# A change to a kernel

A Trainium2 kernel in Tile for eight cores. Each change is traced through the code before it is run; then its result is given, and at the end why.

## The inputs

From the reference program:

~~~python
kernel_name = 'mk_seq_preln_d1_jaxref_r4_7b0c52'
~~~

The reference program's inputs, by name, type and shape, before any split over the cores:

~~~text
L0_attn_x: bfloat16 [2, 2048, 256]
L0_attn_Wq: bfloat16 [256, 256]
L0_attn_Wk: bfloat16 [256, 256]
L0_attn_Wv: bfloat16 [256, 256]
L0_attn_Wb: bfloat16 [256, 4]
L0_attn_conv_q: bfloat16 [256, 1, 4]
L0_attn_conv_k: bfloat16 [256, 1, 4]
L0_attn_conv_v: bfloat16 [256, 1, 4]
L0_attn_g: bfloat16 [64]
L0_attn_Wo: bfloat16 [256, 256]
L0_ffn_centroids: bfloat16 [8, 256]
L0_ffn_routing_bias: bfloat16 [8]
L0_ffn_Wfc_r: bfloat16 [8, 1024, 256]
L0_ffn_Wproj_r: bfloat16 [8, 256, 1024]
L0_ffn_Wfc_sh: bfloat16 [2, 1024, 256]
L0_ffn_Wproj_sh: bfloat16 [2, 256, 1024]
~~~

## The kernel

This version passes the check below. Parts that the changes do not touch are left out, as marked.

~~~python
import numpy as np
import ml_dtypes
import concourse.bass as bass
from concourse import mybir
from concourse.libnrt import PhysicalAddress
from concourse.replica_groups import get_dma_mask_from_physical, logical_to_physical_core_id
AF = mybir.ActivationFunctionType
ALU = mybir.AluOpType
AX = mybir.AxisListType
BF = mybir.dt.bfloat16
F32 = mybir.dt.float32
GROUPS = [list(range(8))]
def input_shard_spec():
    c8 = ("core_a", "core_b", "hbm")
    return {
        "L0_ffn_Wfc_r": (c8, None, None),
        "L0_ffn_Wproj_r": (c8, None, None),
        "L0_ffn_Wfc_sh": ("core_a", ("core_b", "hbm"), None),
        "L0_ffn_Wproj_sh": ("core_a", None, ("core_b", "hbm")),
    }
def _consts():
    i = np.arange(128)
    I, J = i[:, None], i[None, :]
    b64 = (I // 64) == (J // 64)
    c = {}
    c["ident"] = np.eye(128)
    c["head"] = b64.astype(float)
    c["ones"] = np.ones((128, 128))
    hi = float(np.float32(ml_dtypes.bfloat16(64e-5)))
    c["he_hi"] = b64 * hi
    c["he_lo"] = b64 * (64e-5 - hi)
    low = ((I // 64) == (J // 64)) & (J < I)
    m8 = ((I // 8) == (J // 8)) & (J < I)
    c["nl8"] = -(m8.astype(float))
    c["nu8"] = -(m8.T.astype(float))
    c["off8t"] = -((low & ((I // 16) == (J // 16)) & ((I // 8) != (J // 8))).T.astype(float))
    c["off16"] = -((low & ((I // 16) != (J // 16))).astype(float))
    c["idm2"] = -2 * np.eye(128)
    c["tri"] = (I < J).astype(float)
    c["iota1"] = np.tile(np.arange(1, 65), (128, 1))
    c["iota65"] = np.tile(np.arange(65, 129), (128, 1))
    c["io8"] = np.tile(np.arange(8), (128, 4))
    c["sel4"] = np.stack([(i == r) for r in (0, 1, 64, 65)], 1).astype(float)
    c["chunk2"] = np.stack([(i // 64 == r) for r in (0, 1)], 1).astype(float)
    off = {}
    cols = []
    pos = 0
    for k, v in c.items():
        off[k] = (pos, v.shape[1])
        cols.append(v)
        pos += v.shape[1]
    return np.concatenate(cols, 1).astype(ml_dtypes.bfloat16), off
def _percore():
    t = np.zeros((8, 128, 48), np.float32)
    for r in range(8):
        b, s = r // 4, r % 4
        for q in range(8):
            m = 1.0 if (q // 4 == b and q < r) else 0.0
            t[r, :, 16 + q] = m if q else 0.0
            t[r, :, 24 + q] = m
            t[r, :, 32 + q] = (1.0 - m) if q else 0.0
        t[r, :, 8] = 1.0 if s > 0 else 0.0
        t[r, :, 40] = 1.0
        t[r, :, 41] = 1.0 if b == 1 else 0.0
        t[r, :, 42] = -3.0
    return t.reshape(8 * 128, 48)
def kernel(tc, ins, outs):
# ... lines 68 to 71 left out
    pdram = nc.inline_tensor(_percore(), name="kpercore")
    pid = nc.sync.partition_id()
    with (
        tc.sbuf_pool(name="sb", bufs=1) as sb,
        tc.psum_pool(name="ps", bufs=8) as pp,
    ):
        _n = [0]
        TAGS = {"ksq": "s1", "Ysb": "s1", "xn": "s2", "Pk": "s2", "diag": "s3", "lr0": "s3", "qkvT": "s4", "lr1": "s4"}
        KEEP = ("x", "pc", "cst", "idt", "xf", "xfb", "xfT", "cent", "rb", "mv2", "rs2", "s_pj", "ob", "acc", "g_sh", "g_fc0", "g_fc1", "g_pj0", "g_pj1")
        at_cm = tc.sbuf_pool(name="at", bufs=1)
        at = at_cm.__enter__()
        def T(shape, dt=BF, name="t"):
            _n[0] += 1
            return (sb if name in KEEP else at).tile(shape, dt, name=f"{name}_{_n[0]}", tag=TAGS.get(name, f"{name}_{_n[0]}"))
        def P(shape, dt=F32):
            _n[0] += 1
            return pp.tile(shape, dt, name=f"ps_{_n[0]}", tag="b")
        def H(shape, dt=F32):
            _n[0] += 1
            return pp.tile(shape, dt, name=f"ph_{_n[0]}", tag="b")
        E = mybir.EngineType
# ... lines 93 to 95 left out
        nc.gpsimd.memset(wsrc[:], 0.0)
        mv = T([128, 5, 2], F32, "mv")
        nc.gpsimd.memset(mv[:], 1.0)
        eps = T([128, 1], F32, "eps")
        nc.gpsimd.memset(eps[:], 1e-5)
        z0 = T([128, 1], F32, "z0")
        nc.gpsimd.memset(z0[:], 0.0)
        x_sb = T([128, 4, 256], BF, "x")
        idt = T([128, 128], BF, "idt")
# ... lines 105 to 118 left out
        def ld_cw(i, q):
            q.dma_start(out=cw_b[:, i], in_=ins["L0_attn_conv_" + "qkv"[i]][:, :, :].rearrange("(k p) o j -> p k (o j)", p=128))
        def ld_w(i, q):
            q.dma_start(out=wqkv[:, i], in_=ins["L0_attn_W" + "qkv"[i]][:, :].rearrange("(k p) c -> p k c", p=128))
# ... lines 123 to 125 left out
        for hf in range(2):
            nc.sync.dma_start(out=x_sb[:, 2 * hf:2 * hf + 2],
                              in_=x[bass.ds(pid * 512 + 256 * hf, 256), :].rearrange("(t p) d -> p t d", p=128))
        nc.sync.dma_start(out=xh[:], in_=x[bass.ds((pid * 512 + 4093) % 4096, 3), :])
        ld_cw(2, nc.gpsimd)
        ld_cw(0, nc.gpsimd)
        ld_w(2, nc.sync)
        nc.sync.dma_start(out=pc[:], in_=pdram[:, :][bass.ds(pid * 128, 128), :])
        ld_w(0, nc.sync)
        nc.sync.dma_start(out=fs_n[:], in_=ins["L0_ffn_Wfc_sh"][0].rearrange("(t p) d -> p t d", p=128))
        nc.sync.dma_start(out=ps_n[:], in_=ins["L0_ffn_Wproj_sh"][0].rearrange("(t p) f -> p t f", p=128))
        nc.sync.dma_start(out=fr_n[:], in_=ins["L0_ffn_Wfc_r"][0].rearrange("(t p) d -> p t d", p=128))
        nc.sync.dma_start(out=cst[:, 128:], in_=cdram[:, 128:])
        nc.sync.dma_start(out=pr_n[:], in_=ins["L0_ffn_Wproj_r"][0].rearrange("(t p) f -> p t f", p=128))
        def C(k):
            o, w = coff[k]
            return cst[:, o:o + w]
        ident = idt[:]
        nc.scalar.preload_act_table_set("natural_log_exp_and_others")
        def warm(n, dep=None):
            wps = P([128, 512])
            for i in range(n):
                nc.tensor.matmul(wps[:], wsrc[:, 0:128], wsrc[:], start=True, stop=True)
        warm(16)
        def cp(eng, out, in_):
            if eng is nc.scalar:
                eng.copy(out, in_)
            else:
                eng.tensor_copy(out, in_)
        I32 = mybir.dt.int32
        def rsqrt(out, xin, n, np_=128, iters=2):
            y = T([128, n], F32, "nr_y")
            a = T([128, n], F32, "nr_a")
            t = T([128, n], F32, "nr_t")
            y, a, t = y[0:np_], a[0:np_], t[0:np_]
            V = nc.vector
            V.tensor_scalar(y.bitcast(I32), xin.bitcast(I32), 1, None, ALU.logical_shift_right)
            V.tensor_scalar(y.bitcast(I32), y.bitcast(I32), -1, 0x5F3759DF, ALU.mult, ALU.add)
            V.tensor_scalar(a, xin, -0.5, None, ALU.mult)
            for it in range(iters):
                V.tensor_tensor(t, y, y, ALU.mult)
                V.tensor_tensor(t, t, a, ALU.mult)
                V.scalar_tensor_tensor(out if it == iters - 1 else y, t, 1.5, y, ALU.add, ALU.mult)
        diag = T([128, 3, 2, 4, 128], BF, "diag")
        cw = T([128, 4], F32, "cw")
        nc.gpsimd.tensor_copy(cw[:], cw_b[:, 1, 0])
        for j in range(4):
            nc.scalar.activation(diag[:, 1, 0, j], ident, AF.Copy, scale=cw[:, j:j + 1])
        def diag_pool(i, ct):
            n = len(ct)
            nc.gpsimd.tensor_tensor(diag[:, i, ct[0]:ct[-1] + 1].rearrange("p a b c -> p (a b) c"),
                                    ident.unsqueeze(1).to_broadcast([128, 4 * n, 128]),
                                    cw_b[:, i, ct[0]:ct[-1] + 1].rearrange("p a b -> p (a b)").unsqueeze(2).to_broadcast([128, 4 * n, 128]),
                                    ALU.mult)
# ... lines 180 to 186 left out
        nc.gpsimd.dma_start(out=cent[:], in_=ins["L0_ffn_centroids"][:, :])
        nc.gpsimd.dma_start(out=rb_b[:], in_=ins["L0_ffn_routing_bias"][:].partition_broadcast(128))
        st = T([128, 5, 6], F32, "st")
        rs = T([128, 5], F32, "rs")
        xn = T([128, 4, 256], BF, "xn")
        xnh = T([3, 256], BF, "xnh")
        for t in range(4):
            nc.vector.bn_stats(st[:, t], x_sb[:, t])
            nc.vector.bn_aggr(mv[:, t], st[:, t])
        nc.vector.bn_stats(st[0:3, 4], xh[:])
        nc.vector.bn_aggr(mv[0:3, 4], st[0:3, 4])
        for sl, np_ in ((slice(0, 4), 128), (slice(4, 5), 3)):
            nc.scalar.activation(rs[0:np_, sl], mv[0:np_, sl, 1], AF.Ln, bias=eps[0:np_, 0:1])
            nc.scalar.activation(rs[0:np_, sl], rs[0:np_, sl], AF.Exp, scale=-0.5)
        tc.keep_in_program_order(nc.scalar.preload_act_table_set("silu_and_others"))
        xnT = T([128, 2, 516], BF, "xnT")
        pts = []
        for t in range(4):
            nc.vector.tensor_scalar(xn[:, t], x_sb[:, t], mv[:, t, 0:1], rs[:, t:t + 1], ALU.subtract, ALU.mult)
            pt = H([128, 2, 128], BF)
            pts.append(pt)
            for k in range(2):
                nc.tensor.transpose(pt[:, k], xn[:, t, k * 128:k * 128 + 128], ident)
        for t in range(4):
            cp(nc.vector if t < 3 else nc.scalar, xnT[:, :, 4 + 128 * t:132 + 128 * t], pts[t][:])
        nc.vector.tensor_tensor(rs[0:3, 4:5], rs[0:3, 4:5], pc[0:3, 8:9], ALU.mult)
        nc.vector.tensor_scalar(xnh[:], xh[:], mv[0:3, 4, 0:1], rs[0:3, 4:5], ALU.subtract, ALU.mult)
        s_sh = T([128, 2, 2, 256], BF, "s_sh")
        s_fc = T([128, 2, 1024], BF, "s_fc")
        s_pj = T([128, 8, 256], BF, "s_pj")
        def w_sh(eng):
            pt = P([128, 2, 256], BF)
            for k in range(2):
                for f in range(2):
                    nc.tensor.transpose(pt[:, k, f * 128:f * 128 + 128], fs_n[:, f, k * 128:k * 128 + 128], ident)
            cp(eng, s_sh[:, 0], pt[:])
            pt = P([128, 2, 256], BF)
            for f in range(2):
                for k in range(2):
                    nc.tensor.transpose(pt[:, f, k * 128:k * 128 + 128], ps_n[:, k, f * 128:f * 128 + 128], ident)
            cp(eng, s_sh[:, 1], pt[:])
        def w_fc(k, eng):
            for h in range(2):
                pt = P([128, 4, 128], BF)
                for f in range(4):
                    nc.tensor.transpose(pt[:, f], fr_n[:, 4 * h + f, k * 128:k * 128 + 128], ident)
                cp(eng, s_fc[:, k, h * 512:h * 512 + 512], pt[:].rearrange("p f c -> p (f c)"))
        def w_pj(h, eng):
            pt = P([128, 2, 256], BF)
            for f in range(2):
                for k in range(2):
                    nc.tensor.transpose(pt[:, f, k * 128:k * 128 + 128], pr_n[:, k, (2 * h + f) * 128:(2 * h + f) * 128 + 128], ident)
            cp(eng, s_pj[:, 2 * h:2 * h + 2], pt[:])
        g_sh = T([128, 8, 1024], BF, "g_sh")
        g_fc = [T([128, 8, 1024], BF, "g_fc%d" % k) for k in range(2)]
        g_pj = [T([128, 8, 1024], BF, "g_pj%d" % k) for k in range(2)]
        bc_list = [(g_sh, s_sh[:].rearrange("p a b c -> p (a b c)")),
                   (g_fc[0], s_fc[:, 0]), (g_fc[1], s_fc[:, 1]),
                   (g_pj[0], s_pj[:, 0:4].rearrange("p a b -> p (a b)")),
                   (g_pj[1], s_pj[:, 4:8].rearrange("p a b -> p (a b)"))]
        def gather(dst, src):
            with tc.collective(replica_groups=GROUPS, shared_outs=[dst[:]], sems=1) as cc:
                (recv,) = cc.sems
                inc = cc.remote_dma_broadcast_einops(dst[:], src, remote_sem=recv, repeat="R p f -> S p R f")
                cc.wait_inc(recv, 16, acquire=[dst[:]])
        qkvT = T([128, 3, 2, 516], BF, "qkvT")
        for i in (1, 2, 0):
            for ct in range(2):
# ... lines 255 to 258 left out
                if ct == 0:
                    nc.vector.tensor_copy(qkvT[:, i, ct, 4:516], pq[:])
                else:
                    nc.scalar.copy(qkvT[:, i, ct, 4:516], pq[:])
            if i == 2:
# ... lines 264 to 283 left out
        def h64(ap):
            return ap.rearrange("p t (h d) -> p (t h) d", h=4)
        def bc(ap, n):
            return ap.unsqueeze(2).to_broadcast([128, n, 64])
        def conv_tok(i, hf, dst):
            pk = P([128, 2, 256])
            for t2 in range(2):
                t = 2 * hf + t2
                for ct in range(2):
                    for j in range(4):
                        nc.tensor.matmul(pk[:, t2, ct * 128:ct * 128 + 128],
                                         qkvT[:, i, ct, t * 128 + j + 1:t * 128 + j + 129], diag[:, i, ct, j],
                                         start=(j == 0), stop=(j == 3))
            nc.scalar.activation(dst[:, 2 * hf:2 * hf + 2], pk[:], AF.Silu)
        for hf in (1, 0):
# ... lines 299 to 309 left out
        for hf in range(2):
            conv_tok(2, hf, vt)
        w_fc(0, nc.scalar)
        for ct in range(2):
# ... lines 314 to 333 left out
        def H2():
            return H([128, 2, 128])
        def sq(name):
            return [T([128, 2, 128], BF, name + str(s)) for s in range(2)]
        L8, L8T, G, o8T, o16 = sq("L8"), sq("L8T"), sq("G"), sq("o8T"), sq("o16")
        AA = []
# ... lines 340 to 369 left out
        def mm(out, terms):
            for t in range(2):
                for n, (l, r) in enumerate(terms):
                    lt = l[:, t] if len(l.shape) == 3 else l
                    rt = r[:, t] if len(r.shape) == 3 else r
                    nc.tensor.matmul(out[:, t], lt, rt, start=(n == 0), stop=(n == len(terms) - 1))
        def stage(d1, t1, d2=None, t2=None):
            for s in range(2):
                p1 = H2()
                mm(p1, t1(s))
                if d2 is None:
                    if s == 0:
                        nc.scalar.copy(d1[s][:], p1[:])
                    else:
                        nc.vector.tensor_copy(d1[s][:], p1[:])
                else:
                    nc.scalar.copy(d1[s][:], p1[:])
                    p2 = H2()
# ... lines 388 to 394 left out
        Y, Q4T = sq("Y"), sq("Q4T")
        stage(Q4T, lambda s: [(P2[s][:], P2T[s][:]), (ident, ident)], Y, lambda s: [(P2T[s][:], G[s][:]), (ident, G[s][:])])
        X, XT = sq("X8"), sq("X8T")
        stage(X, lambda s: [(Q4T[s][:], Y[s][:])], XT, lambda s: [(Y[s][:], Q4T[s][:])])
# ... lines 399 to 402 left out
        wo = T([128, 2, 256], BF, "wo")
        nc.vector.tensor_scalar(wo[:], wo_b[:], g32[:, 0:1], None, ALU.mult)
        Pm = sq("Pm")
        stage(Pm, lambda s: [(o8T[s][:], X[s][:])])
        D, DT = sq("D"), sq("DT")
        stage(DT, lambda s: [(Pm[s][:], XT[s][:]), (ident, XT[s][:])], D, lambda s: [(XT[s][:], Pm[s][:]), (ident, X[s][:])])
        N, NT = sq("N"), sq("NT")
        stage(N, lambda s: [(DT[s][:], o16[s][:])], NT, lambda s: [(o16[s][:], DT[s][:])])
        Q2T, Y2 = sq("Q2T"), sq("Y2")
        stage(Q2T, lambda s: [(N[s][:], NT[s][:]), (ident, ident)], Y2, lambda s: [(NT[s][:], D[s][:]), (ident, D[s][:])])
        Xf = sq("Xf")
        for s in range(2):
            p1 = H2()
            mm(p1, [(Q2T[s][:], Y2[s][:])])
            (nc.scalar.mul(Xf[s][:], p1[:], 3.0) if s == 0 else nc.vector.tensor_scalar(Xf[s][:], p1[:], 3.0, None, ALU.mult))
        Ysb = T([128, 4, 256], BF, "Ysb")
        Pk = T([128, 4, 256], BF, "Pk")
        Pv = T([128, 4, 256], BF, "Pv")
        pco = H([128, 2, 2, 8])
        pys = []
        for t in range(4):
            py = H([128, 256])
            nc.tensor.matmul(py[:], Xf[t // 2][:, t % 2], kn[:, t], start=True, stop=False)
            nc.tensor.matmul(py[:], C("idm2"), kn[:, t], start=False, stop=True)
            pys.append(py)
        for t in range(4):
            nc.scalar.copy(Ysb[:, t], pys[t][:])
            pv_eng = nc.gpsimd if t < 2 else nc.vector
            nc.vector.tensor_tensor(Pk[:, t], Ysb[:, t], kb[:, t], ALU.mult)
            pv_eng.tensor_tensor(Pv[:, t], Ysb[:, t], vb[:, t], ALU.mult)
        tc.keep_in_program_order(nc.scalar.preload_act_table_set("natural_log_exp_and_others"))
        for t in range(4):
            for ab, src in ((0, Pk), (1, Pv)):
                for ct in range(2):
                    nc.tensor.matmul(pco[:, ab, ct, 2 * t:2 * t + 2], src[:, t, ct * 128:ct * 128 + 128], C("chunk2"),
                                     start=True, stop=True)
        ca = T([128, 2, 8], F32, "ca")
        cb = T([128, 2, 8], F32, "cb")
        cAB = T([128, 2, 2, 9], F32, "cAB")
        cA, cB = cAB[:, 0], cAB[:, 1]
        zer = T([128, 8], F32, "zer")
        nc.gpsimd.memset(zer[:], 0.0)
        nc.gpsimd.memset(cA[:, :, 0:1], 1.0)
        nc.gpsimd.memset(cB[:, :, 0:1], 0.0)
        nc.vector.tensor_scalar(ca[:], pco[:, 0], -1.0, 1.0, ALU.mult, ALU.add)
        nc.vector.tensor_copy(cb[:], pco[:, 1])
        for ct in range(2):
            nc.vector.tensor_tensor_scan(cA[:, ct, 1:9], ca[:, ct], zer[:], 1.0, ALU.mult, ALU.add)
        for ct in range(2):
            nc.vector.tensor_tensor_scan(cB[:, ct, 1:9], ca[:, ct], cb[:, ct], 0.0, ALU.mult, ALU.add)
        exd = T([128, 8, 4], F32, "exd")
        with tc.collective(replica_groups=GROUPS, shared_outs=[exd[:]], sems=1) as cc:
            (recv,) = cc.sems
            inc = cc.remote_dma_broadcast_einops(exd[:], cAB[:].rearrange("p a c n -> p (a c) n")[:, :, 8], remote_sem=recv,
                                                 repeat="R p f -> S p R f")
            cc.wait_inc(recv, 16, acquire=[exd[:]])
        def spec(ap):
            return ap.rearrange("p k (n c) -> p k n c", c=64)[:, :, :, 0:2]
        pqs = H([128, 2, 16])
        for ct in range(2):
            nc.tensor.matmul(pqs[:, ct].rearrange("p (n c) -> p n c", c=2), C("head"),
                             qe[:, ct].rearrange("p (n c) -> p n c", c=64)[:, :, 0:2], start=True, stop=True)
        rqf = rq[:].rearrange("p k n c -> p (k n c)")
        nc.scalar.activation(rqf, pqs[:].rearrange("p k n -> p (k n)"), AF.Ln, bias=z0[:, 0:1], scale=1.0)
        nc.scalar.activation(rqf, rqf, AF.Exp, scale=-0.5)
        pvs = H([128, 2, 16])
        for ct in range(2):
            for t in range(4):
                nc.tensor.matmul(pvs[:, ct, 4 * t:4 * t + 4], vb[:, t, ct * 128:ct * 128 + 128], C("sel4"), start=True, stop=True)
        qn = T([128, 2, 8, 2], F32, "qn")
        nc.vector.tensor_tensor(qn[:], spec(qT[:]), rq[:], ALU.mult)
        sp = T([128, 2, 8, 3], BF, "sp")
        nc.vector.tensor_tensor(sp[:, :, :, 2:3], spec(kbT[:])[:, :, :, 1:2], spec(knT[:])[:, :, :, 0:1], ALU.mult)
        nc.vector.tensor_tensor(sp[:, :, :, 0:2], qn[:], spec(knT[:]), ALU.mult)
        pal = H([128, 24])
        for ct in range(2):
            nc.tensor.matmul(pal[:], C("ones"), sp[:, ct].rearrange("p n c -> p (n c)"), start=(ct == 0), stop=(ct == 1))
        wu = T([128, 2, 2, 8, 2], F32, "wu")
        nc.vector.tensor_copy(wu[:, 0], spec(kbT[:]))
# ... lines 482 to 487 left out
        nc.vector.tensor_tensor(tmp8[:], w4[:, :, :, 0], al[:, :, 2].unsqueeze(1).to_broadcast([128, 4, 8]), ALU.mult)
        nc.vector.tensor_tensor(w4[:, :, :, 1], w4[:, :, :, 1], tmp8[:], ALU.add)
        for i in range(2):
            nc.vector.tensor_tensor(wu[:, i], wu[:, i], al[:, :, 0:2].unsqueeze(1).to_broadcast([128, 2, 8, 2]), ALU.mult)
# ... lines 492 to 502 left out
        for a in range(2):
            nc.vector.tensor_tensor(fAB[:, a], ev[:, a], pc[:, 16 + 8 * a:24 + 8 * a].unsqueeze(1).to_broadcast([128, 2, 8]), ALU.mult)
        nc.vector.tensor_tensor(fAB[:, 0], fAB[:, 0], pc[:, 32:40].unsqueeze(1).to_broadcast([128, 2, 8]), ALU.add)
        sS = T([128, 2, 8], F32, "sS")
        Sd = T([128, 2, 8], F32, "Sd")
        nc.vector.tensor_tensor_scan(sS[:].rearrange("p c r -> p (c r)"), fAB[:, 0].rearrange("p c r -> p (c r)"),
                                     fAB[:, 1].rearrange("p c r -> p (c r)"), 0.0, ALU.mult, ALU.add)
        for ct in range(2):
            nc.vector.scalar_tensor_tensor(Sd[:, ct], cA[:, ct, 0:8], sS[:, ct, 7:8], cB[:, ct, 0:8], ALU.mult, ALU.add)
        ou = [T([128, 2, 256], BF, "ou%d" % i) for i in range(2)]
        osq = [T([128, 2, 256], BF, "osq%d" % i) for i in range(2)]
        oh = [T([128, 2, 256], BF, "oh%d" % i) for i in range(2)]
        lr = [T([128, 2, 256], F32, "lr%d" % i) for i in range(2)]
        lb = [T([128, 2, 256], BF, "lb%d" % i) for i in range(2)]
        x2p = []
        st2 = T([128, 4, 6], F32, "st2")
        mv2 = T([128, 4, 2], F32, "mv2")
        ve2 = T([128, 4], F32, "ve2")
        rs2 = T([128, 4], F32, "rs2")
        for hf in range(2):
            n4 = slice(4 * hf, 4 * hf + 4)
            nc.vector.tensor_tensor(ou[hf][:].rearrange("p k (n c) -> p k n c", c=64),
                                    qT[:, :, 256 * hf:256 * hf + 256].rearrange("p k (n c) -> p k n c", c=64),
                                    Sd[:, :, n4].unsqueeze(3).to_broadcast([128, 2, 4, 64]), ALU.mult)
            so = ou[hf][:].rearrange("p k (n c) -> p k n c", c=64)[:, :, :, 0:2]
            nc.vector.tensor_tensor(so, so, adds[:, :, n4], ALU.add)
            nc.vector.tensor_tensor(osq[hf][:], ou[hf][:], ou[hf][:], ALU.mult)
        for hf in range(2):
            pss = P([128, 2, 256])
            nc.tensor.matmul(pss[:], C("he_hi"), qe[:, :, 256 * hf:256 * hf + 256], start=True, stop=False)
            nc.tensor.matmul(pss[:], C("he_lo"), qe[:, :, 256 * hf:256 * hf + 256], start=False, stop=False)
            nc.tensor.matmul(pss[:], C("head"), osq[hf][:], start=False, stop=True)
            nc.scalar.activation(lr[hf][:], pss[:], AF.Ln, bias=z0[:, 0:1], scale=1.0 / 64)
            nc.scalar.activation(lb[hf][:], lr[hf][:], AF.Exp, scale=-0.5)
            nc.vector.tensor_tensor(oh[hf][:], ou[hf][:], lb[hf][:], ALU.mult)
        for hf in range(2):
            pw = P([128, 2, 256])
            x2p.append(pw)
            for t2 in range(2):
                t = 2 * hf + t2
                nc.tensor.matmul(pw[:, t2], ident, x_sb[:, t], start=True, stop=False)
                for ct in range(2):
                    nc.tensor.matmul(pw[:, t2], oh[hf][:, ct, t2 * 128:t2 * 128 + 128], wo[:, ct], start=False, stop=(ct == 1))
            h2 = slice(2 * hf, 2 * hf + 2)
            for t in (2 * hf, 2 * hf + 1):
                nc.vector.bn_stats(st2[:, t], pw[:, t % 2])
                nc.vector.bn_aggr(mv2[:, t], st2[:, t])
            nc.scalar.activation(rs2[:, h2], mv2[:, h2, 1], AF.Ln, bias=eps[:, 0:1])
            nc.scalar.activation(rs2[:, h2], rs2[:, h2], AF.Exp, scale=-0.5)
        tc.keep_in_program_order(nc.scalar.preload_act_table_set("gelu_and_others"))
        xf = T([128, 4, 256], F32, "xf")
        xfb = T([128, 4, 256], BF, "xfb")
        xfT = T([128, 2, 512], BF, "xfT")
        pts = [H([128, 2, 128], BF) for t in range(4)]
        def xfb_t(t):
            nc.vector.tensor_scalar(xfb[:, t], x2p[t // 2][:, t % 2], mv2[:, t, 0:1], rs2[:, t:t + 1], ALU.subtract, ALU.mult)
            for k in range(2):
                nc.tensor.transpose(pts[t][:, k], xfb[:, t, k * 128:k * 128 + 128], ident)
        def xfT_t(t):
            nc.vector.tensor_copy(xfT[:, :, 128 * t:128 * t + 128], pts[t][:])
        xfb_t(0)
        xfb_t(1)
        xfT_t(0)
        xfb_t(2)
        xfT_t(1)
        xfb_t(3)
        xfT_t(2)
        xfT_t(3)
        at_cm.__exit__(None, None, None)
        wk_cm = tc.sbuf_pool(name="wk", bufs=1, reuse_waits="tile")
        wk = wk_cm.__enter__()
        def W(shape, dt=BF, name="w", tag=None):
            _n[0] += 1
            return wk.tile(shape, dt, name=f"{name}_{_n[0]}", tag=tag or f"{name}_{_n[0]}")
        def fc_w(e, k, f):
            if e < 8:
                return g_fc[k][:, e, f * 128:f * 128 + 128]
            r = (e - 8) * 4 + f // 2
            return g_sh[:, r, k * 256 + (f % 2) * 128:k * 256 + (f % 2) * 128 + 128]
        def pj_w(e, f):
            if e < 8:
                return g_pj[f // 4][:, e, (f % 4) * 256:(f % 4) * 256 + 256]
            r = (e - 8) * 4 + f // 2
            return g_sh[:, r, 512 + (f % 2) * 256:512 + (f % 2) * 256 + 256]
        io8 = C("io8").rearrange("p (t e) -> p t e", t=4)
        hs = [W([128, 8, 512], BF, "hs%d" % i) for i in range(2)]
        def fc1_sh(i):
            for f in range(8):
                p1 = P([128, 512])
                for k in range(2):
                    nc.tensor.matmul(p1[:], fc_w(8 + i, k, f), xfT[:, k], start=(k == 0), stop=(k == 1))
                nc.scalar.activation(hs[i][:, f], p1[:], AF.Gelu)
        ya = []
        def fc2_sh(i, ts):
            for t in ts:
                if i == 0 and t % 2 == 0:
                    ya.append(P([128, 2, 256]))
                for f in range(8):
                    nc.tensor.matmul(ya[t // 2][:, t % 2], hs[i][:, f, t * 128:t * 128 + 128], pj_w(8 + i, f),
                                     start=(i == 0 and t % 2 == 0 and f == 0), stop=False)
        V = nc.vector
        xfl = W([128, 4, 256], BF, "xfl")
        xlT = W([128, 2, 512], BF, "xlT")
        cT = W([128, 2, 8], BF, "cT")
        for t in range(4):
            V.tensor_scalar(xf[:, t], x2p[t // 2][:, t % 2], mv2[:, t, 0:1], rs2[:, t:t + 1], ALU.subtract, ALU.mult)
            V.tensor_tensor(xfl[:, t], xf[:, t], xfb[:, t], ALU.subtract)
        acc = T([128, 4, 256], F32, "acc")
        for hf in range(2):
            V.tensor_tensor(acc[:, 2 * hf:2 * hf + 2], x2p[hf][:], xf[:, 2 * hf:2 * hf + 2], ALU.add)
        fc1_sh(0)
        pc8 = H([128, 2, 8], BF)
        for k in range(2):
            nc.tensor.transpose(pc8[:, k], cent[:, k * 128:k * 128 + 128], ident[0:8, 0:8])
        V.tensor_copy(cT[:], pc8[:])
        for t in range(4):
            pt = H([128, 2, 128], BF)
            for k in range(2):
                nc.tensor.transpose(pt[:, k], xfl[:, t, k * 128:k * 128 + 128], ident)
            V.tensor_copy(xlT[:, :, 128 * t:128 * t + 128], pt[:])
        pr = H([128, 4, 8])
        for t in range(4):
            for n, (a, k) in enumerate(((xfT, 0), (xfT, 1), (xlT, 0), (xlT, 1))):
                nc.tensor.matmul(pr[:, t], a[:, k, t * 128:t * 128 + 128], cT[:, k], start=(n == 0), stop=(n == 3))
        raw = W([128, 4, 8], F32, "raw")
        bal = W([128, 4, 8], F32, "bal")
        mx = W([128, 4, 8], F32, "mx")
        mi = W([128, 4, 8], mybir.dt.uint32, "mi")
        V.tensor_tensor(bal[:], pr[:], rb[:].unsqueeze(1).to_broadcast([128, 4, 8]), ALU.add)
        V.tensor_copy(raw[:], pr[:])
        for t in range(4):
# ... lines 634 to 646 left out
            nc.tensor.matmul(pk[:, 4 + t], C("ones"), sel[:, t], start=True, stop=True)
        rank = W([128, 4, 8], F32, "rank")
# ... lines 649 to 655 left out
        SW = [W([128, 8, 64], BF, "SW%d" % t) for t in range(4)]
        def onehot(out, t, io):
            V.tensor_tensor(out, io.unsqueeze(1).to_broadcast([128, 8, 64]),
                            rank[:, t].unsqueeze(2).to_broadcast([128, 8, 64]), ALU.is_equal)
# ... lines 660 to 665 left out
        V.reduce_sum(sg[:].rearrange("p j t -> p (j t)"), ohr[:].rearrange("p j t e -> p (j t) e"), axis=AX.X)
        nc.scalar.activation(sg[:], sg[:], AF.Tanh, scale=0.5)
        V.tensor_tensor(w2[:, 0], sg[:, 0], sg[:, 1], ALU.subtract)
        nc.scalar.activation(w2[:, 0], w2[:, 0], AF.Tanh, scale=0.25)
        V.tensor_scalar(w2[:, 1], w2[:, 0], -0.5, 0.5, ALU.mult, ALU.add)
        V.tensor_scalar(w2[:, 0], w2[:, 0], 0.5, 0.5, ALU.mult, ALU.add)
        V.tensor_tensor(ohr[:], oh2[:], w2[:].unsqueeze(3).to_broadcast([128, 2, 4, 8]), ALU.mult)
        wt = W([128, 4, 8], F32, "wt")
        V.tensor_tensor(wt[:], ohr[:, 0], ohr[:, 1], ALU.add)
        def weigh(eng, t):
            eng.tensor_tensor(SW[t][:], S1[t][:], wt[:, t].unsqueeze(2).to_broadcast([128, 8, 64]), ALU.mult)
# ... lines 677 to 679 left out
        fc2_sh(0, range(4))
        yT = [W([128, 2, 4, 2, 64], BF, "yT%d" % i) for i in range(2)]
        for i in range(2):
            nc.gpsimd.memset(yT[i][:], 0.0)
        _, ns = nc.values_load_multi_w_load_instructions(reg[0:1, 0:8], engines=[E.PE, E.DVE, E.Activation],
                                                         min_val=1, max_val=64)
        RR = []
        for eng, st_, m in ((nc.tensor, 64, 4), (nc.scalar, 64, 8), (nc.vector, 64, 8), (nc.vector, 128, 8)):
            rs_ = [eng.shape_register(i) for i in range(8)] if len(RR) < 3 else [eng.shape_register(8 + i) for i in range(8)]
            for g in range(2):
                eng.move_shape(rs_[4 * g:4 * g + 4], [[(1, ns[4 * g + i]), (st_, m)] for i in range(4)])
            RR.append(rs_)
        RP, RA, RV, RV2 = RR
        xgs, hes, Ps, ys = {}, {}, {}, {}
        def shp(ap, R, e):
            return ap if R is None else ap.shape_from_register(R[e])
        def pr_gather(p, S, pg):
            xgs[p] = W([128, 2, 2, 4, 64], BF, "xg", tag="xg%d" % (p % 2))
            for k in range(2):
                for t in range(4):
                    nc.tensor.matmul(pg[k][:, t], xfb[:, t, k * 128:k * 128 + 128], S[t][:, 2 * p:2 * p + 2],
                                     start=True, stop=True)
                cp(nc.scalar if k == 0 else V, xgs[p][:, k].rearrange("p e t c -> p t e c"), pg[k][:])
        def ex_fc1(e, p1s, dyn=True):
            hes[e] = W([128, 8, 4, 64], BF, "he", tag="he%d" % (e % 2))
            R, A = (RP, RA) if dyn else (None, None)
            for f2 in range(4):
                p1 = p1s(f2)
                for f in range(2):
                    for k in range(2):
                        nc.tensor.matmul(shp(p1[:, f], R, e), fc_w(e, k, 2 * f2 + f),
                                         shp(xgs[e // 2][:, k, e % 2], R, e), start=(k == 0), stop=(k == 1))
                nc.scalar.activation(shp(hes[e][:, 2 * f2:2 * f2 + 2].rearrange("p f t c -> p (f t) c"), A, e),
                                     shp(p1[:].rearrange("p f t c -> p (f t) c"), A, e), AF.Gelu)
        def ex_fc2(e, p2, dyn=True):
            R = RP if dyn else None
            for k in range(2):
                for f in range(8):
                    nc.tensor.matmul(shp(p2[:, k], R, e), pj_w(e, f)[:, k * 128:k * 128 + 128],
                                     shp(hes[e][:, f], R, e), start=(f == 0), stop=(f == 7))
            V.tensor_copy(shp(yT[(e // 2) % 2][:, :, :, e % 2].rearrange("p k t c -> p (k t) c"), RV2 if dyn else None, e),
                          shp(p2[:].rearrange("p k t c -> p (k t) c"), RV if dyn else None, e))
        def pr_P(p, S, pp_):
            for t in range(4):
                nc.tensor.transpose(pp_[:, t], S[t][:, 2 * p:2 * p + 2].rearrange("p e c -> p (e c)"), ident)
            Ps[p] = W([128, 4, 128], BF, "P", tag="P%d" % (p % 2))
            V.tensor_copy(Ps[p][:], pp_[:])
        def pr_ytr(p, py):
            ys[p] = W([128, 4, 256], BF, "y", tag="y%d" % (p % 2))
            for hf in range(2):
                for t in (2 * hf, 2 * hf + 1):
                    for k in range(2):
                        nc.tensor.transpose(py[:, t, k * 128:k * 128 + 128],
                                            yT[p % 2][:, k, t].rearrange("p e c -> p (e c)"), ident)
                cp(nc.scalar if hf == 0 else V, ys[p][:, 2 * hf:2 * hf + 2], py[:, 2 * hf:2 * hf + 2])
        def pr_scatter(p, dst, first=False):
            for t in range(4):
                nc.tensor.matmul(dst[t // 2][:, t % 2], Ps[p][:, t], ys[p][:, t], start=(first and t % 2 == 0),
                                 stop=(p == 3 and t % 2 == 1))
        def PG():
            return [P([128, 4, 2, 64]) for k in range(2)]
        def P1(f2):
            return P([128, 2, 4, 64])
        fc2_sh(1, range(0, 2))
        pr_gather(0, S1, PG())
        fc2_sh(1, range(2, 4))
        for e in range(8):
            p = e // 2
            ex_fc1(e, P1)
            if e % 2 == 0:
# ... lines 750 to 753 left out
                pr_P(p, SW, P([128, 4, 128], BF))
            else:
                if p:
                    pr_ytr(p - 1, P([128, 4, 256], BF))
# ... lines 758 to 763 left out
        big = nc.values_load(reg[0:1, 8:9], engines=[E.PE, E.Activation, E.DVE, E.Pool], min_val=0, max_val=128)
        with tc.If(big > 64):
            for t in range(4):
                onehot(S1[t][:], t, C("iota65"))
# ... lines 768 to 772 left out
            for p in range(4):
                pr_gather(p, S1, [q[:].rearrange("p f t c -> p (f t c)").rearrange("p (t e c) -> p t e c", t=4, e=2) for q in pa])
                for e in (2 * p, 2 * p + 1):
                    ex_fc1(e, lambda f2: pa[f2 % 2], dyn=False)
                    ex_fc2(e, pa[0], dyn=False)
                pr_P(p, SW, pc_)
                pr_ytr(p, pb)
                pr_scatter(p, yx, first=(p == 0))
            for hf in range(2):
                V.tensor_tensor(acc[:, 2 * hf:2 * hf + 2], yx[hf][:], acc[:, 2 * hf:2 * hf + 2], ALU.add)
        ob = T([128, 4, 256], BF, "ob")
        for hf in range(2):
            V.tensor_tensor(ob[:, 2 * hf:2 * hf + 2], ya[hf][:], acc[:, 2 * hf:2 * hf + 2], ALU.add)
        ms.__exit__(None, None, None)
        of = W([128, 8, 1024], BF, "of")
        ofl = outs[0][:, :, :].flatten_outer_dims().rearrange("(r t p) d -> p r t d", r=8, p=128)
        ofv = of[:].rearrange("p r (t d) -> p r t d", t=4)
        with tc.collective(replica_groups=GROUPS, shared_outs=[of[:]], sems=2) as cc:
            for arm in tc.SwitchCoreId([E.Pool, E.SP], n=128):
                base, rank = arm.logical - arm.logical % 8, arm.logical % 8
                def phys(r):
                    return logical_to_physical_core_id(base + r, arm.node_id_4)
                dst = PhysicalAddress.from_phys(phys(0), node_id=arm.node_id_4)
                if rank:
                    cc.remote_dma(of[:, rank], ob[:].rearrange("p t d -> p (t d)"), remote_sem=cc.sems[rank // 4], pid=dst.pnc,
                                  routing_id=dst.rid, dma_engine_mask=get_dma_mask_from_physical(phys(rank), phys(0)))
                else:
                    cc.wait_entry_barrier(synchronizes=[of[:]])
                    nc.sync.dma_start(out=ofl[:, 0], in_=ob[:])
                    for g, rs_ in enumerate((range(1, 4), range(4, 8))):
                        got = sum(get_dma_mask_from_physical(phys(r), phys(0)).bit_count() for r in rs_)
                        cc.wait_inc(cc.sems[g], got, acquire=[of[:, rs_[0]:rs_[-1] + 1]])
                        nc.sync.dma_start(out=ofl[:, rs_[0]:rs_[-1] + 1], in_=ofv[:, rs_[0]:rs_[-1] + 1])
        wk_cm.__exit__(None, None, None)
~~~

## The check

Each version is built for the chip and then run in the instruction-level simulator with its race detector on. The run must end, and the outputs must be finite and agree with the reference within bounds. A version can fail by a data race, a semaphore race, a deadlock, NaN or inf, wrong values, a read of memory that it has not written, or a refusal by the build. The simulator fills memory that was never written with NaN and refuses most reads of bytes that still belong to an earlier tile. Tile gives a tile its slot at its first write; tiles of one tag take their slots in the order in which the code first writes them, while other ready work may be reordered; a deadlock over slots is found when the kernel is built. The race detector takes semaphore waits and drains, with what follows from them, as order. Queue order serves between TensorE's matmuls and transposes, except in the row-tile case below; on another engine it does not order a compute instruction's write after an earlier compute instruction's read, whatever the distance. It also counts as data races, when nothing orders them, two engines on one PSUM bank and 32-partition quadrant, reads included; two matmuls from different row tiles of one tiling mode into one bank and quadrant; and two Pool instructions in which different Q7 cores both read or both write the same 16 partitions, the cores being counted from each operand's start partition. A wait on an engine's compute instruction covers its earlier compute instructions. Most reads of SBUF or PSUM bytes last written under another tensor's name are refused, padding included.

## Change 1, to the kernel above

~~~diff
--- before.py
+++ after.py
@@ -42,6 +42,8 @@
     c["io8"] = np.tile(np.arange(8), (128, 4))
     c["sel4"] = np.stack([(i == r) for r in (0, 1, 64, 65)], 1).astype(float)
     c["chunk2"] = np.stack([(i // 64 == r) for r in (0, 1)], 1).astype(float)
+    c["nchunk2"] = -c["chunk2"]
+    c["pini"] = np.tile(np.repeat([1.0, 0.0], 16)[None, :], (128, 1))
     off = {}
     cols = []
     pos = 0
@@ -141,7 +143,7 @@
             o, w = coff[k]
             return cst[:, o:o + w]
         ident = idt[:]
-        nc.scalar.preload_act_table_set("natural_log_exp_and_others")
+        nc.scalar.preload_act_table_set("abs_reciprocal_sqrt_and_small")
         def warm(n, dep=None):
             wps = P([128, 512])
             for i in range(n):
@@ -196,8 +198,7 @@
         nc.vector.bn_stats(st[0:3, 4], xh[:])
         nc.vector.bn_aggr(mv[0:3, 4], st[0:3, 4])
         for sl, np_ in ((slice(0, 4), 128), (slice(4, 5), 3)):
-            nc.scalar.activation(rs[0:np_, sl], mv[0:np_, sl, 1], AF.Ln, bias=eps[0:np_, 0:1])
-            nc.scalar.activation(rs[0:np_, sl], rs[0:np_, sl], AF.Exp, scale=-0.5)
+            nc.scalar.activation(rs[0:np_, sl], mv[0:np_, sl, 1], AF.Abs_reciprocal_sqrt, bias=eps[0:np_, 0:1])
         tc.keep_in_program_order(nc.scalar.preload_act_table_set("silu_and_others"))
         xnT = T([128, 2, 516], BF, "xnT")
         pts = []
@@ -430,26 +431,25 @@
             pv_eng = nc.gpsimd if t < 2 else nc.vector
             nc.vector.tensor_tensor(Pk[:, t], Ysb[:, t], kb[:, t], ALU.mult)
             pv_eng.tensor_tensor(Pv[:, t], Ysb[:, t], vb[:, t], ALU.mult)
-        tc.keep_in_program_order(nc.scalar.preload_act_table_set("natural_log_exp_and_others"))
+        tc.keep_in_program_order(nc.scalar.preload_act_table_set("abs_reciprocal_sqrt_and_small"))
+        nc.tensor.matmul(pco[:].rearrange("p a c n -> p (a c n)"), C("ones")[0:1], C("pini")[0:1], start=True, stop=False)
         for t in range(4):
             for ab, src in ((0, Pk), (1, Pv)):
                 for ct in range(2):
-                    nc.tensor.matmul(pco[:, ab, ct, 2 * t:2 * t + 2], src[:, t, ct * 128:ct * 128 + 128], C("chunk2"),
-                                     start=True, stop=True)
-        ca = T([128, 2, 8], F32, "ca")
-        cb = T([128, 2, 8], F32, "cb")
+                    nc.tensor.matmul(pco[:, ab, ct, 2 * t:2 * t + 2], src[:, t, ct * 128:ct * 128 + 128],
+                                     C("chunk2" if ab else "nchunk2"), start=False, stop=(t == 3 and ab == 1 and ct == 1))
         cAB = T([128, 2, 2, 9], F32, "cAB")
         cA, cB = cAB[:, 0], cAB[:, 1]
         zer = T([128, 8], F32, "zer")
         nc.gpsimd.memset(zer[:], 0.0)
         nc.gpsimd.memset(cA[:, :, 0:1], 1.0)
         nc.gpsimd.memset(cB[:, :, 0:1], 0.0)
-        nc.vector.tensor_scalar(ca[:], pco[:, 0], -1.0, 1.0, ALU.mult, ALU.add)
+        for ct in range(2):
+            nc.vector.tensor_tensor_scan(cA[:, ct, 1:9], pco[:, 0, ct], zer[:], 1.0, ALU.mult, ALU.add)
+        cb = T([128, 2, 8], F32, "cb")
         nc.vector.tensor_copy(cb[:], pco[:, 1])
         for ct in range(2):
-            nc.vector.tensor_tensor_scan(cA[:, ct, 1:9], ca[:, ct], zer[:], 1.0, ALU.mult, ALU.add)
-        for ct in range(2):
-            nc.vector.tensor_tensor_scan(cB[:, ct, 1:9], ca[:, ct], cb[:, ct], 0.0, ALU.mult, ALU.add)
+            nc.vector.tensor_tensor_scan(cB[:, ct, 1:9], pco[:, 0, ct], cb[:, ct], 0.0, ALU.mult, ALU.add)
         exd = T([128, 8, 4], F32, "exd")
         with tc.collective(replica_groups=GROUPS, shared_outs=[exd[:]], sems=1) as cc:
             (recv,) = cc.sems
@@ -463,8 +463,7 @@
             nc.tensor.matmul(pqs[:, ct].rearrange("p (n c) -> p n c", c=2), C("head"),
                              qe[:, ct].rearrange("p (n c) -> p n c", c=64)[:, :, 0:2], start=True, stop=True)
         rqf = rq[:].rearrange("p k n c -> p (k n c)")
-        nc.scalar.activation(rqf, pqs[:].rearrange("p k n -> p (k n)"), AF.Ln, bias=z0[:, 0:1], scale=1.0)
-        nc.scalar.activation(rqf, rqf, AF.Exp, scale=-0.5)
+        nc.scalar.activation(rqf, pqs[:].rearrange("p k n -> p (k n)"), AF.Abs_reciprocal_sqrt, bias=z0[:, 0:1], scale=1.0)
         pvs = H([128, 2, 16])
         for ct in range(2):
             for t in range(4):
@@ -512,13 +511,18 @@
         ou = [T([128, 2, 256], BF, "ou%d" % i) for i in range(2)]
         osq = [T([128, 2, 256], BF, "osq%d" % i) for i in range(2)]
         oh = [T([128, 2, 256], BF, "oh%d" % i) for i in range(2)]
-        lr = [T([128, 2, 256], F32, "lr%d" % i) for i in range(2)]
         lb = [T([128, 2, 256], BF, "lb%d" % i) for i in range(2)]
         x2p = []
         st2 = T([128, 4, 6], F32, "st2")
         mv2 = T([128, 4, 2], F32, "mv2")
         ve2 = T([128, 4], F32, "ve2")
         rs2 = T([128, 4], F32, "rs2")
+        nb2 = T([128, 4], F32, "nb2")
+        xfb = T([128, 4, 256], BF, "xfb")
+        def nbias(sl):
+            nc.vector.scalar_tensor_tensor(nb2[:, sl], mv2[:, sl, 0], -1.0, rs2[:, sl], ALU.mult, ALU.mult)
+        def xfb_act(t):
+            nc.scalar.activation(xfb[:, t], x2p[t // 2][:, t % 2], AF.Identity, bias=nb2[:, t:t + 1], scale=rs2[:, t:t + 1])
         for hf in range(2):
             n4 = slice(4 * hf, 4 * hf + 4)
             nc.vector.tensor_tensor(ou[hf][:].rearrange("p k (n c) -> p k n c", c=64),
@@ -532,8 +536,7 @@
             nc.tensor.matmul(pss[:], C("he_hi"), qe[:, :, 256 * hf:256 * hf + 256], start=True, stop=False)
             nc.tensor.matmul(pss[:], C("he_lo"), qe[:, :, 256 * hf:256 * hf + 256], start=False, stop=False)
             nc.tensor.matmul(pss[:], C("head"), osq[hf][:], start=False, stop=True)
-            nc.scalar.activation(lr[hf][:], pss[:], AF.Ln, bias=z0[:, 0:1], scale=1.0 / 64)
-            nc.scalar.activation(lb[hf][:], lr[hf][:], AF.Exp, scale=-0.5)
+            nc.scalar.activation(lb[hf][:], pss[:], AF.Abs_reciprocal_sqrt, bias=z0[:, 0:1], scale=1.0 / 64)
             nc.vector.tensor_tensor(oh[hf][:], ou[hf][:], lb[hf][:], ALU.mult)
         for hf in range(2):
             pw = P([128, 2, 256])
@@ -547,25 +550,26 @@
             for t in (2 * hf, 2 * hf + 1):
                 nc.vector.bn_stats(st2[:, t], pw[:, t % 2])
                 nc.vector.bn_aggr(mv2[:, t], st2[:, t])
-            nc.scalar.activation(rs2[:, h2], mv2[:, h2, 1], AF.Ln, bias=eps[:, 0:1])
-            nc.scalar.activation(rs2[:, h2], rs2[:, h2], AF.Exp, scale=-0.5)
-        tc.keep_in_program_order(nc.scalar.preload_act_table_set("gelu_and_others"))
+                if t == 2:
+                    nbias(slice(0, 2))
+                    xfb_act(0)
+            nc.scalar.activation(rs2[:, h2], mv2[:, h2, 1], AF.Abs_reciprocal_sqrt, bias=eps[:, 0:1])
         xf = T([128, 4, 256], F32, "xf")
-        xfb = T([128, 4, 256], BF, "xfb")
         xfT = T([128, 2, 512], BF, "xfT")
         pts = [H([128, 2, 128], BF) for t in range(4)]
-        def xfb_t(t):
+        def xfb_dve(t):
             nc.vector.tensor_scalar(xfb[:, t], x2p[t // 2][:, t % 2], mv2[:, t, 0:1], rs2[:, t:t + 1], ALU.subtract, ALU.mult)
+        def xfT_t(t):
             for k in range(2):
                 nc.tensor.transpose(pts[t][:, k], xfb[:, t, k * 128:k * 128 + 128], ident)
-        def xfT_t(t):
             nc.vector.tensor_copy(xfT[:, :, 128 * t:128 * t + 128], pts[t][:])
-        xfb_t(0)
-        xfb_t(1)
+        xfb_dve(1)
+        nbias(slice(2, 4))
+        xfb_act(2)
+        tc.keep_in_program_order(nc.scalar.preload_act_table_set("gelu_and_others"))
         xfT_t(0)
-        xfb_t(2)
+        xfb_dve(3)
         xfT_t(1)
-        xfb_t(3)
         xfT_t(2)
         xfT_t(3)
         at_cm.__exit__(None, None, None)
@@ -726,11 +730,10 @@
             V.tensor_copy(Ps[p][:], pp_[:])
         def pr_ytr(p, py):
             ys[p] = W([128, 4, 256], BF, "y", tag="y%d" % (p % 2))
+            for t in range(4):
+                for k in range(2):
+                    nc.tensor.transpose(py[:, t, k * 128:k * 128 + 128], yT[p % 2][:, k, t].rearrange("p e c -> p (e c)"), ident)
             for hf in range(2):
-                for t in (2 * hf, 2 * hf + 1):
-                    for k in range(2):
-                        nc.tensor.transpose(py[:, t, k * 128:k * 128 + 128],
-                                            yT[p % 2][:, k, t].rearrange("p e c -> p (e c)"), ident)
                 cp(nc.scalar if hf == 0 else V, ys[p][:, 2 * hf:2 * hf + 2], py[:, 2 * hf:2 * hf + 2])
         def pr_scatter(p, dst, first=False):
             for t in range(4):
@@ -787,20 +790,25 @@
         of = W([128, 8, 1024], BF, "of")
         ofl = outs[0][:, :, :].flatten_outer_dims().rearrange("(r t p) d -> p r t d", r=8, p=128)
         ofv = of[:].rearrange("p r (t d) -> p r t d", t=4)
-        with tc.collective(replica_groups=GROUPS, shared_outs=[of[:]], sems=2) as cc:
+        with tc.collective(replica_groups=GROUPS, shared_outs=[of[:]], sems=4) as cc:
             for arm in tc.SwitchCoreId([E.Pool, E.SP], n=128):
                 base, rank = arm.logical - arm.logical % 8, arm.logical % 8
                 def phys(r):
                     return logical_to_physical_core_id(base + r, arm.node_id_4)
                 dst = PhysicalAddress.from_phys(phys(0), node_id=arm.node_id_4)
-                if rank:
-                    cc.remote_dma(of[:, rank], ob[:].rearrange("p t d -> p (t d)"), remote_sem=cc.sems[rank // 4], pid=dst.pnc,
-                                  routing_id=dst.rid, dma_engine_mask=get_dma_mask_from_physical(phys(rank), phys(0)))
-                else:
+                for hf in range(2):
+                    hs_ = slice(512 * hf, 512 * hf + 512)
+                    if rank:
+                        cc.remote_dma(of[:, rank, hs_], ob[:, 2 * hf:2 * hf + 2].rearrange("p t d -> p (t d)"),
+                                      remote_sem=cc.sems[2 * hf + rank // 4], pid=dst.pnc, routing_id=dst.rid,
+                                      dma_engine_mask=get_dma_mask_from_physical(phys(rank), phys(0)))
+                if rank == 0:
                     cc.wait_entry_barrier(synchronizes=[of[:]])
                     nc.sync.dma_start(out=ofl[:, 0], in_=ob[:])
-                    for g, rs_ in enumerate((range(1, 4), range(4, 8))):
-                        got = sum(get_dma_mask_from_physical(phys(r), phys(0)).bit_count() for r in rs_)
-                        cc.wait_inc(cc.sems[g], got, acquire=[of[:, rs_[0]:rs_[-1] + 1]])
-                        nc.sync.dma_start(out=ofl[:, rs_[0]:rs_[-1] + 1], in_=ofv[:, rs_[0]:rs_[-1] + 1])
+                    for hf in range(2):
+                        for g, rs_ in enumerate((slice(1, 4), slice(4, 8))):
+                            got = sum(get_dma_mask_from_physical(phys(r), phys(0)).bit_count() for r in range(rs_.start, rs_.stop))
+                            cc.wait_inc(cc.sems[2 * hf + g], got, acquire=[of[:, rs_, 512 * hf:512 * hf + 512]])
+                            for t in (2 * hf, 2 * hf + 1):
+                                nc.sync.dma_start(out=ofl[:, rs_, t], in_=ofv[:, rs_, t])
         wk_cm.__exit__(None, None, None)
~~~

### Trace

1. The diff, hunk by hunk.
 - `_consts`: `nchunk2` (2 columns) and `pini` (32 columns) are appended to the bf16 table, after `chunk2`.
 - First preload: set name changes to `abs_reciprocal_sqrt_and_small`.
 - `rs`: Ln then Exp becomes one `AF.Abs_reciprocal_sqrt` with bias `eps`.
 - `pco`: an opening matmul over all 32 columns, 16 matmuls with `start=False`, `ca` gone, both scans read PSUM, `cb` allocated later.
 - `rq`: one activation from `pqs`.
 - `lr` removed; `nb2` added; `xfb` allocated earlier, with helpers `nbias` and `xfb_act`.
 - `lb`: one activation from `pss`.
 - Second norm: `rs2` in one activation, `xfb` split between ACT (t = 0, 2) and DVE (t = 1, 3), transposes moved into `xfT_t`, gelu preload moved.
 - `pr_ytr`: eight transposes first, then two copies.
 - Final collective: `sems=4`, two remote DMAs per sender, four waits, eight stores from `of`.

2. Constants. `np.repeat([1.0, 0.0], 16)` has 32 entries; `[None, :]` tiled by `(128, 1)` gives 128 by 32. The negated `chunk2` is 128 by 2. `coff` comes from the same loop that concatenates, so the old offsets stand. The load `cst[:, 128:] <- cdram[:, 128:]` runs to the end of both. The declarations of `cst` and `cdram` are left out. Growth is 34 columns, 68 bytes a partition.

3. Opening matmul of `pco`. lhsT is `C("ones")[0:1]`, [1,128]; rhs is `C("pini")[0:1]`, [1,32]. Both start at partition 0 and are bf16, K = 1, M = 128, N = 32. Flattening (a c n) of [2,2,8] puts ab = 0 in columns 0-15 and ab = 1 in 16-31. The product is thus 1.0 in the first sixteen columns and 0.0 in the rest, which is what `1 - sum` and `sum` need.

4. Is the accumulation sound? The Trainium skill's PSUM page says that a `first_mm` matmul clears the bits of the bank over the quadrants written, and then sets them on its columns. M = 128 covers four quadrants, so all 32 columns hold a value with the bit set. First trip t=0, ab=0, ct=0: columns 0:2, bit set, adds the negated chunk sum to 1. Middle trip t=2, ab=0, ct=1: columns 8+4=12:14, adds to 1. Last trip t=3, ab=1, ct=1: columns 24+6=30:32, adds to 0, with `stop=True`. No later `start=True` hits this bank before the reads, and each pair of columns gets exactly one addition.

5. Can the opening matmul race with the sixteen? It uses one row of the array and they use 128, so they are not two row tiles of one tiling mode. Both begin at row 0. The TensorE page states that matmuls start and complete in program order, and each later output overlaps the opening one, so Tile keeps that order too. No conflict arises from this pair.

6. Slots for `pco`. Its first write stays after the four `py` matmul pairs, so the order within tag `b` is unchanged: py0 to py3, pco, pqs, pvs. Five of eight banks are taken at that point, and the `pys` are freed by `Ysb` copies that wait on nothing from `pco`. No cycle.

7. The scans. `tensor_tensor_scan(cA[:, ct, 1:9], pco[:, 0, ct], zer[:], ...)` has one PSUM input and one SBUF input. The second has `pco[:, 0, ct]` with `cb`, and `cb` is copied to SBUF first. By the PSUM page the chip reads the second of two PSUM tensor inputs of a VectorE instruction as zeros; the `tensor_copy(cb[:], pco[:, 1])` line keeps this scan from having two. All start at partition 0. Shapes are [128,8] throughout, fp32. cA's column 0 and cB's column 0 are still set by Pool, and columns 1:9 by DVE. `exd` reads column 8, written by both scans.

8. Activations. Ln then Exp(-0.5·) equals 1/sqrt for positive input. `rs`: var + 1e-5, positive. `lb`: pss/64, positive through the `he_hi`/`he_lo` term. `rq`: `pqs` is a sum under the head mask; the old Ln needed it positive too. Whether the new function is in the named set cannot be checked on the printed lines, but the name says so. Accuracy: the skill warns of `Rsqrt`, not of this function. Routing needs care: `rs2` is a positive factor common to a token's row, and every consumer of `xf` uses the same `rs2`, but `bal` adds `rb`, which `rs2` does not scale.

9. Does dropping `lr` remove an ordering? `lr0` shared tag `s3` with `diag`, `lr1` shared `s4` with `qkvT`. Nothing else now takes over those bytes under those tags, so only waits for reuse vanish. The unused TAGS entries do nothing.

10. `xfb` traced. hf=0: pw0, stats for t=0,1, then `rs2[:, 0:2]`. hf=1, t=2: after its `bn_aggr`, `nbias(slice(0, 2))` reads `mv2[:, 0:2, 0]` and `rs2[:, 0:2]`, both written on the previous trip; `xfb_act(0)` reads `x2p[0][:, 0]`. Identity gives x·rs + (−mean·rs), the same as (x − mean)·rs. Then t=3 and `rs2[:, 2:4]`. After the loop: `xfb_dve(1)`, `nbias(slice(2, 4))`, `xfb_act(2)`, `xfb_dve(3)`. Each `xfT_t(t)` comes after its own `xfb` write: 0 and 1 both precede `xfT_t(0)`/`xfT_t(1)`, 2 was written before the preload, 3 before `xfT_t(1)`. No unwritten read.

11. ACT reads `x2p` in PSUM while DVE also reads it (`xfb_dve(1)` on bank pw0). Is that a bank conflict? Tile serializes any same-bank pair of two engines within a tensor, so these get waits. Lifetime: `nb2` goes to pool `at`, and its last reader `xfb_act(2)` precedes `at_cm.__exit__`; `xfb`, `mv2` and `rs2` are in KEEP and survive to the later `xf` loop. In the router scores, `xfl = xf - xfb` absorbs the rounding difference between the ACT and DVE forms; the experts read `xfb` and `xfT` without it.

12. The gelu preload stands after the last `rs2` and `xfb_act(2)`, and is kept in program order. Identity is a filler function in every set by the ScalarE page.

13. `pr_ytr`: `py` is [128,4,256] bf16, 2 KiB, one bank. All eight transposes write, then ACT copies 0:2 and DVE 2:4. Tile orders those two readers of one bank. Same bytes as before.

14. Final collective. A sender of rank 5 issues hf=0 to `of[:, 5, 0:512]` on sem 1 and hf=1 to `of[:, 5, 512:1024]` on sem 3. Rank 2 uses 0 and 2. Sources are `ob[:, 0:2]` and `ob[:, 2:4]`, 512 elements each. On core 0, sem `2*hf+g` collects one DMA from each rank of the group, so `got` is the same sum of mask bits as for one DMA before. No semaphore serves two halves, so increments cannot be mixed.

15. Stores. For hf=1, t = 2, 3: `ofv[:, rs_, t]` covers columns 512:768 and 768:1024, inside the acquired `512:1024`. `ofl[:, rs_, t]` is [128,3,256] or [128,4,256], matching. Row 0 is written from `ob`. Late second-half arrivals touch other bytes than the first-half stores read. The entry barrier on `of` is still there.

16. Weighing. No fault was found. The riskiest new access is the accumulation into `pco`, closed by the opening matmul's `start=True` over all 32 columns; next is the half-wise gather, closed by `cc.sems[2 * hf + g]`. What stays open is the accuracy and set membership of the new function, and the unseen declaration of `cst`. The forecast is a pass.

Verdict before the run: it passes the check (chance of passing: 77 in 100).

### Result

The version passed the check.

## Why change 1 passed

A near version read memory that it had not written, or went out of bounds:

~~~text
concourse.bass_interp.WorkerFailure: Worker process crashed during simulation: 1 (exit code 1), 3 (exit code 1), 4 (exit code 1), 5 (exit code 1), 6 (exit code 1), 7 (exit code 1), 8 (exit code 1)
Worker 1 raised RuntimeError: Attempt to read data for sbuf tensor nb2_201_841 (id: 131) accessed memory that's uninitialized
(The other workers' errors are in this exception's `raised`, and on stderr.)
~~~

From that version to this one:

~~~diff
--- before.py
+++ after.py
@@ -553,7 +553,6 @@
                 if t == 2:
                     nbias(slice(0, 2))
+                    xfb_act(0)
             nc.scalar.activation(rs2[:, h2], mv2[:, h2, 1], AF.Abs_reciprocal_sqrt, bias=eps[:, 0:1])
-            if hf == 0:
-                xfb_act(0)
         xf = T([128, 4, 256], F32, "xf")
         xfT = T([128, 2, 512], BF, "xfT")
~~~

The easiest place to break is the new bias column `nb2`. It is written only by `nbias`, in two halves, and read by `xfb_act` through `bias=nb2[:, t:t + 1]`. Tile orders a read after the writes that the code has already issued, so the call order decides.

In this version `xfb_act(0)` stands directly under `nbias(slice(0, 2))`, inside `if t == 2:`. By then the trip hf = 0 has written `mv2[:, 0:2]` and `rs2[:, 0:2]`, so `nbias` has valid inputs and column 0 of `nb2` is written before ACT reads it. `xfb_act(2)` likewise follows `nbias(slice(2, 4))`.

The near version called `xfb_act(0)` under `if hf == 0:`, at the end of the first trip. `nbias(slice(0, 2))` runs only at t = 2, in the second trip. The ACT read therefore came before any write of `nb2`, and the message names exactly that tensor: `nb2_201_841` "accessed memory that's uninitialized". The rule comes from the check: unwritten memory may as a rule not be read. The two differing places account for worker 1's message fully; the other workers' errors are not printed.

The trace in hindsight. The forecast was right; step 10 decided it by placing `nbias(slice(0, 2))` and then `xfb_act(0)` in the trip hf = 1. Step 5 gives "they are not two row tiles of one tiling mode" for K = 1 against K = 128; the pass shows no conflict was reported. TensorE order would not serve across row tiles of one tiling mode, so the step needs that clause, and both matmuls begin at row 0. Step 8 rested on the set's name, and step 2 on left-out declarations; the pass settles in the simulator that the build accepts them and that the values stay within bounds. It does not settle the function's accuracy on the chip (not run). Step 16 ranked the `pco` accumulation as riskiest, while the near version failed at `nb2`, which step 10 had closed.

To carry over. When a helper that fills a bias column and the activation that reads it are placed inside an unrolled loop, run the trips by hand and check that the filling call is issued before the reading call.
